# A change to a kernel

A Trainium2 kernel in raw Bass. Each change is traced through the code before it is run; then its result is given, and at the end why.

## The inputs

From the reference program:

~~~python
kernel_name = 'mk_decoder_postln_d1_seqx_r4_8a495b'
~~~

The reference program's inputs, by name, type and shape:

~~~text
x: float32 [4, 512, 256]
ctx_1024: float32 [4, 1601, 256]
L0_attn_in_proj_w: float32 [768, 256]
L0_attn_in_proj_b: float32 [768]
L0_attn_out_proj_w: float32 [256, 512]
L0_attn_out_proj_b: float32 [256]
L0_attn_dyn_w: float32 [240, 256]
L0_attn_dyn_b: float32 [240]
L0_xattn_w_q: float32 [256, 1024]
L0_xattn_w_kv: float32 [256, 2048]
L0_xattn_w_out: float32 [1024, 256]
L0_xattn_b_out: float32 [256]
L0_ffn_Wg: float32 [256, 8]
L0_ffn_W1: float32 [8, 256, 512]
L0_ffn_b1: float32 [8, 512]
L0_ffn_W2: float32 [8, 512, 256]
L0_ffn_b2: float32 [8, 256]
~~~

## The kernel

This version passes the check below. Parts that the changes do not touch are left out, as marked.

~~~python
from contextlib import ExitStack
import concourse.bass as bass
from concourse import mybir
P = 128
F32 = mybir.dt.float32
F32R = mybir.dt.float32r
U32 = mybir.dt.uint32
ALU = mybir.AluOpType
ACT = mybir.ActivationFunctionType
AX = mybir.AxisListType
B, N, E = 4, 512, 256
EC = E // P
NC = N // P
M = 1601
SH_, SD = 16, 16
TAPS, PAD_L = 15, 7
# ... lines 17 to 19 left out
MT = (M + P - 1) // P
M_LAST = M - (MT - 1) * P
CW = 402
KC0 = [0, CW, 2 * CW, M - CW]
NE, HID, TOPK = 8, 512, 2
HC = HID // P
QKV = 3 * E
DYN = SH_ * TAPS
ALLW = QKV + DYN
HALF = ALLW // 2
EPS = 1e-5
def sems(ctx, nc, names):
    return {n: ctx.enter_context(nc.semaphore(n)) for n in names.split()}
def need(eng, sem, value):
    if not isinstance(value, int) or value > 0:
        eng.wait_ge(sem, value)
def self_attention(nc, a, X, consts, loads, x1_hi, x1_lo):
    ident, ones, neghalf = consts["ident"], consts["ones"], consts["neghalf"]
    with ExitStack() as ctx:
        def sb(name, shape, dt=F32):
            return ctx.enter_context(nc.sbuf_tensor("sa_" + name, shape, dt))
        w_raw = sb("w_raw", [P, EC, ALLW])
        w_hi = sb("w_hi", [P, EC, ALLW], F32R)
        w_lo = sb("w_lo", [P, EC, ALLW], F32R)
        wv_nat = sb("wv_nat", [P, EC, E])
        dynT = sb("dynT", [P, EC, DYN])
        bv_col = sb("bv_col", [P, EC])
        bv_wide = sb("bv_wide", [P, EC, P])
        bias = sb("bias", [P, ALLW])
# ... lines 49 to 52 left out
        sel_raw, sel = sb("sel_raw", [P, P]), sb("sel", [P, P], F32R)
        bias2, bo2 = sb("bias2", [P, ALLW], F32R), sb("bo2", [P, E], F32R)
        xT = sb("xT", [P, 2, EC, B, P])
        xT_hi = sb("xT_hi", [P, 2, EC, B, P], F32R)
        xT_lo = sb("xT_lo", [P, 2, EC, B, P], F32R)
# ... lines 58 to 65 stand in the diff
        cprod = sb("cprod", [P, B, E])
        csum = sb("csum", [P, 2, E])
        cat = sb("cat", [P, B, 2 * E])
        cat_hi = sb("cat_hi", [P, 2, 2 * E], F32R)
        cat_lo = sb("cat_lo", [P, 2, 2 * E], F32R)
        y = sb("y", [P, B, E])
        st = sb("st", [P, B, 6])
        mv = sb("mv", [P, B, 2])
# ... lines 74 to 88 stand in the diff
        RSTD_AT = 2
        def run(steps, order):
            for c in range(NC + 2):
                for name in order.split():
                    step, d = steps[name[0]]
                    if (0 if d < 1 else 1) <= c + d < NC:
                        if len(name) > 1:
                            step(c + d, int(name[1:]))
                        else:
                            step(c + d)
        @block.sync
        def _(sp):
            sp.dma_start(wv_nat[:], a["w_v"].rearrange("(k p) n -> p k n", p=P)).then_inc(s["fold_in"], 16)
            sp.dma_start(dynT[:], a["dynT"].rearrange("(k p) n -> p k n", p=P)).then_inc(s["fold_in"], 16)
            sp.dma_start(bv_col[:], a["b_v"]).then_inc(s["fold_in"], 16)
            sp.dma_start(w_raw[:, :, 0:QKV], a["w_inT"].rearrange("(k p) n -> p k n", p=P)).then_inc(s["w_in"], 16)
            for c in range(NC):
# ... lines 106 to 108 left out
                    src = a["xT"].rearrange("(k p) (t c n) -> p k t c n", p=P, t=B, c=NC)[:, k, :, c, :]
                    sp.dma_start(xT[:, c % 2, k], src).then_inc(x_in[c % 2], 16)
                if c == 0:
                    sp.dma_start(bias[:, 0:QKV], a["b_in"].broadcast_to([P, QKV])).then_inc(s["b_in"], 16)
# ... lines 113 to 119 stand in the diff
                c, t = n // B, n % B
                sp.wait_ge(s["x1_hi_done"], n + 1)
                sp.dma_start(x1_hi[t][:, :, c * P:(c + 1) * P], x1s_hi[:, n % 2].bitcast(F32)).then_inc(x1_out[n % 2], 16)
                sp.wait_ge(s["x1_lo_done"], n + 1)
# ... lines 124 to 127 left out
        def _(pool):
            pool.memset(ones[:], 1.0)
            pool.memset(neghalf[:], -0.5)
            pool.memset(ident[:], 0.0).then_inc(s["pstep"], 1)
            pool.wait_ge(s["pstep"], 1)
            nc.gpsimd.affine_select(out=ident[:], in_=ident[:], compare_op=ALU.not_equal, fill=1.0, base=0,
                                    pattern=[[-1, P]], channel_multiplier=1).then_inc(s["const_ready"], 1)
            def split_x(c):
                pool.wait_ge(s["x_hi_done"], c + 1)
                nc.gpsimd.tensor_tensor(xT_lo[:, c % 2], xT[:, c % 2], xT_hi[:, c % 2].bitcast(F32),
                                        ALU.subtract).then_inc(s["x_lo_done"], 1)
            def conv(c, t):
                w = tap[:, t, :, PAD_L - t:PAD_L - t + B].rearrange("p h i -> p i h")
                for i in range(B):
                    ins = nc.gpsimd.tensor_tensor(
                        cprod[:, i].rearrange("p (h d) -> p h d", d=SD),
                        qkv[:, c % 2, i, 2 * E:3 * E].rearrange("p (h d) -> p h d", d=SD),
                        w[:, i].unsqueeze(2).broadcast_to([P, SH_, SD]), ALU.mult)
# ... lines 146 to 148 left out
                nc.gpsimd.tensor_tensor(csum[:], cprod[:, 0:2], cprod[:, 2:4], ALU.add).then_inc(s["conv_step"], 1)
                pool.wait_ge(s["conv_step"], k + 2)
                need(pool, s["cat_tr"], B * (c - 1) + t + 1)
                nc.gpsimd.tensor_tensor(cat[:, t, E:2 * E], csum[:, 0], csum[:, 1],
                                        ALU.add).then_inc(s["conv_step"], 1)
                pool.wait_ge(s["conv_step"], k + 3)
            def deviation(c):
                pool.wait_ge(s["var_ready"], c + 1)
# ... lines 157 to 166 stand in the diff
                logits = qkv[:, c % 2, :, QKV:ALLW].rearrange("p t (h k) -> p t h k", k=TAPS)
                pool.wait_ge(s["tap_max"], c + 1)
                for t in range(B):
                    ins = nc.gpsimd.tensor_tensor(tap[:, t], logits[:, t],
                                                  tmx[:, t].unsqueeze(2).broadcast_to([P, SH_, TAPS]), ALU.subtract)
                ins.then_inc(s["tap_sub"], 1)
                pool.wait_ge(s["tap_inv"], c + 1)
                for t in range(B):
                    ins = nc.gpsimd.tensor_tensor(tap[:, t], tap[:, t],
                                                  tden[:, t].unsqueeze(2).broadcast_to([P, SH_, TAPS]), ALU.mult)
                ins.then_inc(s["tap_w"], 1)
                pool.wait_ge(s["tap_w"], c + 1)
                for t in range(B):
                    conv(c, t)
                    if t == 1 and c + 2 < NC:
# ... lines 182 to 203 stand in the diff
                if t == 0:
# ... lines 205 to 227 stand in the diff
                if t == 0:
                    pe.wait_ge(s["attn_done"], c + 1)
# ... lines 230 to 239 stand in the diff
                n = B * c + t
                if n == 0:
                    pe.wait_ge(s["w_lo_done"], 3)
                    pe.wait_ge(s["bo_ready"], 1)
                pe.wait_ge(s["cat_lo_done"], n + 1)
                need(pe, s["y_ready"], n)
                for q, (cc, ww) in enumerate(((cat_hi, wo_hi), (cat_lo, wo_hi), (cat_hi, wo_lo))):
# ... lines 247 to 249 left out
                nc.tensor.matmul(ps_out[:, 0:E], sel[:], bo2[:], start=False, stop=True).then_inc(s["out_mm"], 1)
            def turn_x1(c, t):
                n = B * c + t
                pe.wait_ge(s["x1_done"], n + 1)
                need(pe, s["x1_lo_done"], n)
                for k in range(EC):
                    ins = nc.tensor.transpose(ps_x1[:, k * P:(k + 1) * P], X[:, t * NC + c, k * P:(k + 1) * P],
                                              ident[:])
                ins.then_inc(s["x1_tr"], 1)
            steps = dict(P=(project, 1), C=(turn_cat, -1), O=(project_out, -1), X=(turn_x1, -2))
            for t in range(B):
                project(0, t)
            run(steps, "C0 X0 C1 P0 X1 O0 C2 P1 P2 X2 O1 C3 X3 O2 O3 P3")
        @block.scalar
        def _(act):
            def split_x(c):
                act.wait_ge(x_in[c % 2], 16 * EC * (c // 2 + 1))
                if c >= 2:
                    act.wait_ge(s["qkv_mm"], 2 * B * (c - 1))
                nc.scalar.copy(xT_hi[:, c % 2], xT[:, c % 2]).then_inc(s["x_hi_done"], 1)
            def exp_taps(c):
                act.wait_ge(s["tap_sub"], c + 1)
                nc.scalar.activation(tap[:], tap[:], ACT.Exp).then_inc(s["tap_exp"], 1)
            def exp_scores(c):
                act.wait_ge(s["score_sub"], c + 1)
                nc.scalar.activation(sc[:], sc[:], ACT.Exp, scale=SD ** -0.5).then_inc(s["score_exp"], 1)
            def high_cat(c, t):
# ... lines 277 to 283 stand in the diff
                if n >= 2:
                    act.wait_ge(x1_out[n % 2], 32 * (n // 2))
                nc.scalar.copy(x1s_hi[:, n % 2], ps_x1[:, 0:E].rearrange("p (k n) -> p k n", k=EC))\
                    .then_inc(s["x1_hi_done"], 1)
            def take(c, t):
                n = B * c + t
                if t == 0 and c >= 2:
                    act.wait_ge(s["attn_done"], c - 1)
# ... lines 292 to 299 stand in the diff
            act.wait_ge(s["fold_evac"], 1)
            nc.scalar.copy(w_hi[:, :, QKV:ALLW], w_raw[:, :, QKV:ALLW]).then_inc(s["w_hi_done"], 1)
            act.wait_ge(s["step"], 2)
            nc.scalar.copy(sel[:], sel_raw[:])
            act.wait_ge(s["fold_evac"], 2)
# ... lines 305 to 317 stand in the diff
            def link(ins):
                done[0] += 1
                ins.then_inc(s["step"], 1)
                dve.wait_ge(s["step"], done[0])
            link(nc.vector.memset(sel_raw[:], 0.0))
            nc.vector.memset(sel_raw[0:1], 1.0)
            link(nc.vector.memset(sel_raw[32:33], 1.0))
            dve.wait_ge(s["const_ready"], 1)
            dve.wait_ge(s["fold_in"], 48)
            for ec in range(EC):
# ... lines 328 to 337 stand in the diff
                nc.vector.tensor_tensor(w_lo[:, :, cols], w_raw[:, :, cols], w_hi[:, :, cols].bitcast(F32),
                                        ALU.subtract).then_inc(s["w_lo_done"], 1)
            low = slice(32, 64)
            dve.wait_ge(s["bias_hi"], 1)
            nc.vector.tensor_tensor(bias2[low], bias[low], bias2[low].bitcast(F32), ALU.subtract)\
                .then_inc(s["bias_ready"], 1)
            def split_out(c):
# ... lines 345 to 347 left out
                nc.vector.tensor_tensor(wo_lo[:], wo_raw[:], wo_hi[:].bitcast(F32), ALU.subtract)\
                    .then_inc(s["w_lo_done"], 1)
                dve.wait_ge(s["bias_hi"], 2)
                nc.vector.tensor_tensor(bo2[low], bo[low], bo2[low].bitcast(F32), ALU.subtract)\
                    .then_inc(s["bo_ready"], 1)
            def tap_maxima(c):
                dve.wait_ge(s["qkv_ready"], 2 * B * (c + 1))
# ... lines 355 to 372 stand in the diff
                    link(nc.vector.tensor_reduce(tden[:], tap[:], AX.X, ALU.add))
# ... lines 374 to 389 stand in the diff
                                                 ALU.add))
                    need(dve, s["cat_tr"], B * c)
                    nc.vector.tensor_tensor(cat[:, :, 0:E], prod[:, :, 0:E], prod[:, :, E:2 * E], ALU.add)\
                        .then_inc(s["attn_done"], 1)
# ... lines 394 to 405 stand in the diff
                nc.vector.tensor_tensor(y[:, t], ps_out[:, 0:E], X[:, t * NC + c], ALU.add).then_inc(s["y_ready"], 1)
                dve.wait_ge(s["y_ready"], n + 1)
                ins = nc.vector.bn_stats(st[:, t], y[:, t])
                if t == B - 1:
                    link(ins)
            def statistics(c):
# ... lines 412 to 422 stand in the diff
                if n >= 2:
                    dve.wait_ge(x1_out[n % 2], 32 * (n // 2))
# ... lines 425 to 433 stand in the diff
MX_BEFORE = (0, 0, 1, 0, 0, 0, 0, 0, 0, 0, 1, 0, 1)
MX_BEHIND = (1, 1, 1, 1, 1, 1, 1, 1, 1, 1, 1, 1, 1)
def pexp_buffer(t):
# ... lines 437 to 439 left out
def first_keys(p):
    return [("K", p, 0), ("Q", p), ("K", p, 1)]
def first_round():
    steps = [("LDC",), ("LDA",), ("LDB",), ("X1",), ("WA",), ("CX", 0), ("CX", 1), ("WB",)] + first_keys(0)
    steps += [("K", 0, 2), ("K", 0, 3)]
    todo = maxima_of(0)
    for t in range(MT):
        for _ in range(2 if t < len(todo) - MT else 1):
            steps += todo.pop(0)
        steps.append(("V", t))
    for group in todo:
        steps += group
    return steps + [("SH", 0)] + first_keys(1)
def block(p, more, maxima, tail):
    steps = []
    def some(k):
        for _ in range(k):
            if maxima:
                steps.extend(maxima.pop(0))
    for t in range(MT):
        some(MX_BEFORE[t])
        steps.append(("S", p, t))
        some(MX_BEHIND[t])
        before, behind = more.get(t, ((), ()))
        steps.extend(before)
        if t % 2 == 1 and t >= 3:
            steps += [("PV", p, t - 3), ("PV", p, t - 2)]
        steps.extend(behind)
    some(len(maxima))
    steps += [("PV", p, t) for t in range(MT - 3, MT)]
    return steps + tail
def chain(p, back):
    return {3: ([("RS", p)], []), 4: ([], [("R1", p, 0)]), 5: ([], [("R1", p, 1)]), 6: ([], [("R1", p, 2)]),
            7: ([], [("R1", p, 3), ("R2", p)]), 8: ([], [("R3", p), ("R4", p)]),
# ... lines 474 to 477 left out
        for t, (before, behind) in part.items():
# ... lines 479 to 481 left out
def one_round(first=False, batch_ends=False, last=False):
    own = {1: ([], [("K", 1, 2), ("K", 1, 3)])}
    loads = {0: ([], ([] if last else [("LDB",)]) + [("LDA",)]), 10: ([], [("WA",)])}
    if batch_ends:
        loads = join(loads, {0: ([], [("LDC",)]), 2: ([], [("X1",)]), 5: ([], [("CX", 0)]), 8: ([], [("CX", 1)])})
    tail = [("SH", 1)] + ([] if last else first_keys(0))
    steps = block(0, join(own, loads, {} if first else chain(1, 1)), maxima_of(1), tail)
# ... lines 489 to 496 left out
class Count:
    def __init__(self, before, steps, prev):
        self.before, self.here, self.prev, self.jobs, self.njobs = before, {}, prev, {}, 0
        self.prologue = not prev
        self.total = {}
        for st in steps:
# ... lines 503 to 510 left out
        if st[0] in RING_JOBS:
# ... lines 512 to 521 left out
        if st in self.jobs:
# ... lines 523 to 526 left out
    def take(self, st):
# ... lines 528 to 533 left out
def walk(eng, handle):
    def run(i, steps, before, prev):
        n = Count(before, steps, prev)
        n.start()
        for st in steps:
            handle(i, n, st)
            n.take(st)
        return n
    opening = run(-1, first_round(), {}, {})
    inner, ending = one_round(), one_round(batch_ends=True)
    zero = run(0, one_round(first=True), opening.total, opening.left())
# ... lines 545 to 549 left out
    with eng.Fori(0, B - 1) as b:
        with eng.Fori(0, QUADS - 2) as j:
            run(QUADS * b + 1 + j, inner, before(3 * b + j, b), left)
        run(QUADS * b + 3, ending, before(3 * b + 2, b), left)
        run(QUADS * b + 4, inner, before(3 * b + 2, b + 1), left)
    with eng.Fori(0, QUADS - 2) as j:
        run(QUADS * (B - 1) + 1 + j, inner, before(3 * (B - 1) + j, B - 1), left)
    run(QUADS * B - 1, one_round(last=True), before(3 * B - 1, B - 1), left)
WA_W = EC * (P + P + 2 * P) + 2 * E
WB_W = EC * 2 * P
class FirstLoads:
    def __init__(self, nc, ctx):
# ... lines 562 to 571 stand in the diff
    ctx_raw, wa_raw, wb_raw = loads.ctx_raw, loads.wa_raw, loads.wb_raw
    ident, ones = consts["ident"], consts["ones"]
    with ExitStack() as ctx:
        def sb(name, shape, dt=F32):
            return ctx.enter_context(nc.sbuf_tensor("xa_" + name, shape, dt))
        ctx_hi = sb("ctx_hi", [P, EC, M], F32R)
        ctx_lo = sb("ctx_lo", [P, EC, M], F32R)
        wa_hi, wa_lo = sb("wa_hi", [P, WA_W], F32R), sb("wa_lo", [P, WA_W], F32R)
        wb_hi, wb_lo = sb("wb_hi", [P, WB_W], F32R), sb("wb_lo", [P, WB_W], F32R)
        xh, xl = sb("xh", [P, EC, N], F32R), sb("xl", [P, EC, N], F32R)
        k_hi = [sb(f"k_hi{p}", [P, M], F32R) for p in range(2)]
        k_lo = [sb(f"k_lo{p}", [P, M], F32R) for p in range(2)]
        q_hi = [sb(f"q_hi{p}", [P, N], F32R) for p in range(2)]
        q_lo = [sb(f"q_lo{p}", [P, N], F32R) for p in range(2)]
        q_neg = [sb(f"q_neg{p}", [P, N], F32R) for p in range(2)]
        row_one = sb("row_one", [P, P], F32R)
        v = sb("v", [P, MT, 4 * XD])
        pexp = sb("pexp", [P, NPB, 2, N])
        total = [sb(f"total{p}", [P, 2, N]) for p in range(2)]
        parts = sb("parts", [P, 2, NC, 4])
        negmax = sb("negmax", [P, NC, P])
        pv_sb, sums, inv, att = (sb(x, [P, N]) for x in ("pv_sb", "sums", "inv", "att"))
        att_hi, att_lo = sb("att_hi", [P, N], F32R), sb("att_lo", [P, N], F32R)
        ps_s = ctx.enter_context(nc.psum_tensor("ps_s", [P, 2, 2, N], F32))
        ps_pv = ctx.enter_context(nc.psum_tensor("ps_pv", [P, N], F32))
# ... lines 597 to 603 stand in the diff
        drained = [s[f"drained{r}"] for r in range(RING)]
        block = ctx.enter_context(nc.Block())
        def w_a(t, part, k):
            at = (k * P, EC * P + k * P, 2 * EC * P + k * 2 * P)[part]
# ... lines 608 to 628 left out
        def _(sp):
            def handle(i, n, st):
                kind = st[0]
                if n.prologue and kind in ("LDC", "LDA", "LDB"):
                    return
                if kind == "LDC":
                    need(sp, s["ctx_lo_done"], n.of("CX"))
                    sp.dma_start(ctx_raw[:], a["ctxT"][bass.ds(next_batch(i), 1)]
                                 .rearrange("b (k p) m -> p (b k) m", p=P)).then_inc(s["ctx_in"], 16)
                elif kind == "LDA":
                    need(sp, s["wa_lo_done"], n.of("WA"))
                    sp.dma_start(wa_raw[:], a["pack_a"][bass.ds(pack_at(i), 1)].rearrange("b p w -> p (b w)"))\
                        .then_inc(s["wa_in"], 16)
                elif kind == "LDB":
                    need(sp, s["wb_lo_done"], n.of("WB"))
                    sp.dma_start(wb_raw[:], a["pack_b"][bass.ds(pack_at(i), 1)].rearrange("b p w -> p (b w)"))\
                        .then_inc(s["wb_in"], 16)
                elif kind == "X1":
                    if not n.prologue:
# ... lines 648 to 654 left out
        def _(pe):
            def take_bank(n):
                r = n.slot()
                need(pe, drained[r], n.of("ring%d" % r))
# ... lines 659 to 663 left out
            def handle(i, n, st):
# ... lines 665 to 692 left out
                elif kind == "K":
                    p, c = st[1:]
                    r = take_bank(n)
                    if c == 0:
                        if p == 0:
                            pe.wait_ge(s["ctx_lo_done"], n.of("CX"))
                            pe.wait_ge(s["wa_lo_done"], n.of("WA"))
                        else:
                            pe.wait_ge(s["wb_lo_done"], n.of("WB"))
# ... lines 702 to 705 left out
                elif kind == "Q":
                    p = st[1]
                    r = take_bank(n)
                    pe.wait_ge(s["x1_in"], 32 * n.of("X1"))
# ... lines 710 to 712 left out
                elif kind == "MX":
                    p, c, h, q = st[1:]
                    r = take_bank(n)
                    kr, kc = n.job(("K", p, c))
                    pe.wait_ge(drained[kr], kc)
# ... lines 718 to 760 left out
        def _(act):
            def handle(i, n, st):
                kind = st[0]
                if kind == "S":
                    p, t = st[1:]
                    act.wait_ge(s["scores_ready"], n.of("S") + 1)
# ... lines 767 to 772 left out
                elif kind == "PV" and st[2] == MT - 1:
                    act.wait_ge(s["pv_done"], n.of("PV") + 1)
                    need(act, s["att_done"], n.of("R2"))
                    nc.scalar.copy(pv_sb[:], ps_pv[:]).then_inc(s["pv_copied"], 1)
                elif kind == "K":
# ... lines 778 to 781 left out
                    nc.scalar.copy(k_hi[p][:, KC0[c] + skip:KC0[c] + CW], ps_ring[:, r, skip:CW])\
                        .then_inc(s["k_hi_done"], 1)
                elif kind == "Q":
# ... lines 785 to 787 left out
                    nc.scalar.copy(q_hi[p][:], ps_ring[:, r, :]).then_inc(s["q_hi_done"], 1)
                elif kind == "RS":
                    r = n.slot()
                    act.wait_ge(filled[r], n.of("ring%d" % r) + 1)
                    need(act, s["inv_ready"], n.of("R1"))
                    nc.scalar.copy(sums[:], ps_ring[:, r, :]).then_inc(drained[r], 1)
                elif kind == "R3":
                    act.wait_ge(s["att_done"], n.of("R3") + 1)
                    nc.scalar.copy(att_hi[:], att[:]).then_inc(s["att_hi_done"], 1)
                elif kind == "SH":
# ... lines 798 to 800 left out
                    nc.scalar.copy(q_neg[p][:], ps_ring[:, r, :]).then_inc(drained[r], 1)
                elif kind == "V":
# ... lines 803 to 805 left out
                    nc.scalar.copy(v[0:rows(t), t, :], ps_ring[0:rows(t), r, 0:4 * XD]).then_inc(drained[r], 1)
                elif kind == "CX":
                    k = st[1]
                    act.wait_ge(s["ctx_in"], 16 * n.of("LDC"))
                    if k == 0 and not n.prologue:
                        r, c = n.job(("K", 1, 3))
                        act.wait_ge(filled[r], c)
                    nc.scalar.copy(ctx_hi[:, k], ctx_raw[:, k]).then_inc(s["ctx_hi_done"], 1)
                elif kind == "WA":
                    act.wait_ge(s["wa_in"], 16 * n.of("LDA"))
                    nc.scalar.copy(wa_hi[:], wa_raw[:]).then_inc(s["wa_hi_done"], 1)
                elif kind == "WB":
                    act.wait_ge(s["wb_in"], 16 * n.of("LDB"))
                    nc.scalar.copy(wb_hi[:], wb_raw[:]).then_inc(s["wb_hi_done"], 1)
            walk(act, handle)
        def add(pool, n, st):
# ... lines 822 to 824 left out
            need(pool, s["add_done"], n.of("ADD"))
            first = pexp[0:m, b0] if t == 1 else total[p][0:m]
            nc.gpsimd.tensor_tensor(total[p][0:m], first, pexp[0:m, buf], ALU.add).then_inc(s["add_done"], 1)
        @block.gpsimd
        def _(pool):
            def handle(i, n, st):
# ... lines 831 to 836 stand in the diff
                    nc.gpsimd.tensor_tensor(ctx_lo[:, k], ctx_raw[:, k], ctx_hi[:, k].bitcast(F32), ALU.subtract)\
                        .then_inc(s["ctx_lo_done"], 1)
                elif kind == "WA":
                    pool.wait_ge(s["wa_hi_done"], n.of("WA") + 1)
                    nc.gpsimd.tensor_tensor(wa_lo[:], wa_raw[:], wa_hi[:].bitcast(F32), ALU.subtract)\
                        .then_inc(s["wa_lo_done"], 1)
                elif kind == "WB":
                    pool.wait_ge(s["wb_hi_done"], n.of("WB") + 1)
                    nc.gpsimd.tensor_tensor(wb_lo[:], wb_raw[:], wb_hi[:].bitcast(F32), ALU.subtract)\
                        .then_inc(s["wb_lo_done"], 1)
            walk(pool, handle)
        @block.vector
        def _(dve):
# ... lines 850 to 856 left out
            def handle(i, n, st):
                kind = st[0]
                if kind == "CX" and st[1] == 1:
                    dve.wait_ge(s["ctx_hi_done"], n.of("CX") + 1)
                    nc.vector.tensor_tensor(ctx_lo[:, 1], ctx_raw[:, 1], ctx_hi[:, 1].bitcast(F32), ALU.subtract)\
                        .then_inc(s["ctx_lo_done"], 1)
                elif kind == "K":
# ... lines 864 to 868 left out
                    nc.vector.tensor_tensor(k_lo[p][:, cols], ps_ring[:, r, skip:CW],
                                            k_hi[p][:, cols].bitcast(F32), ALU.subtract).then_inc(drained[r], 1)
                elif kind == "Q":
                    p = st[1]
                    r = n.slot()
                    dve.wait_ge(s["q_hi_done"], n.of("Q") + 1)
                    nc.vector.tensor_tensor(q_lo[p][:], ps_ring[:, r, :], q_hi[p][:].bitcast(F32), ALU.subtract)\
                        .then_inc(drained[r], 1)
                elif kind == "MX":
# ... lines 878 to 880 left out
                    nc.vector.tensor_reduce(parts[:, h, q, c:c + 1], ps_ring[:, r, 0:CW], AX.X, ALU.max)\
                        .then_inc(drained[r], 1)
                elif kind == "SH":
# ... lines 884 to 886 left out
                    for h, col in ((0, 0), (1, XD)):
                        nc.vector.tensor_reduce(negmax[:, :, col:col + 1], parts[:, h], AX.X, ALU.max, negate=True)\
                            .then_inc(s["shift_ready"], 1)
                elif kind == "R1":
                    if st[2] == 0:
                        r, c = n.job(("RS", st[1]))
                        dve.wait_ge(drained[r], c)
                        need(dve, s["att_done"], n.of("R2"))
                    cs = slice(st[2] * N // 4, (st[2] + 1) * N // 4)
                    nc.vector.reciprocal(inv[:, cs], sums[:, cs]).then_inc(s["inv_ready"], 1)
                elif kind == "R2":
                    dve.wait_ge(s["inv_ready"], n.of("R1"))
                    dve.wait_ge(s["pv_copied"], n.of("R2") + 1)
                    need(dve, s["att_ready"], n.of("R4"))
                    nc.vector.tensor_tensor(att[:], pv_sb[:], inv[:], ALU.mult).then_inc(s["att_done"], 1)
                elif kind == "R4":
                    dve.wait_ge(s["att_hi_done"], n.of("R4") + 1)
                    nc.vector.tensor_tensor(att_lo[:], att[:], att_hi[:].bitcast(F32), ALU.subtract)\
                        .then_inc(s["att_ready"], 1)
# ... lines 906 to 911 stand in the diff
            walk(dve, handle)
ASG = TOPK * B * NC
NBK = B * N * TOPK // P + NE - 1
YROWS = TOPK * B * N + NBK * P
def experts(nc, a, X, consts, out):
    ident, ones, neghalf = consts["ident"], consts["ones"], consts["neghalf"]
    T = B * NC
    BF16 = mybir.dt.bfloat16
    x2 = nc.dram_tensor("x2", [B * N, E], F32, kind="Internal").ap()
    ybuf = nc.dram_tensor("ybuf", [YROWS, E], F32, kind="Internal").ap()
    with ExitStack() as ctx:
        def sb(name, shape, dt=F32):
            return ctx.enter_context(nc.sbuf_tensor("ex_" + name, shape, dt))
        WW = EC * HID + HC * E
# ... lines 926 to 933 left out
        st_, mv, rstd = sb("st", [P, T, 6]), sb("mv", [P, T, 2]), sb("rstd", [P, T])
# ... lines 935 to 944 left out
        run = sb("run", [P, NE, T])
# ... lines 946 to 968 left out
        sel = sb("sel", [P, 2, P], F32R)
        with ExitStack() as short:
            w_raw = [short.enter_context(nc.sbuf_tensor(f"ex_w_raw{p}", [P, WW + HC], F32)) for p in range(2)]
# ... lines 972 to 978 left out
        s = sems(ctx, nc, "const_in w_in0 w_in1 w_hi_done w_lo_done var_ready rstd_half rstd_ready x_done x2_out xT_tr "
# ... lines 980 to 993 left out
        def _(sp):
            sp.dma_start(wg[:], a["Wg"].rearrange("(k p) e -> p k e", p=P)).then_inc(s["const_in"], 16)
            sp.dma_start(b2_raw[:], a["b2"]).then_inc(s["const_in"], 16)
            for p in range(2):
                sp.dma_start(w_raw[p][:], pack[p]).then_inc(w_in[p], 16)
# ... lines 999 to 1002 left out
            for e in range(2, NE):
                sp.wait_ge(s["w_lo_done"], e - 1)
                sp.dma_start(w_raw[e % 2][:], pack[e]).then_inc(w_in[e % 2], 16)
# ... lines 1006 to 1011 left out
            for b in range(B):
                sp.wait_ge(s["fdone"], NC * (b + 1))
                sp.dma_start(out[b].rearrange("(t p) e -> p t e", p=P), X[:, tiles(b), :]).then_inc(s["stored"], 16)
# ... lines 1015 to 1157 left out
        def _(act):
# ... lines 1159 to 1161 left out
            def take_weights(e):
                act.wait_ge(w_in[e % 2], 16 * (e // 2 + 1))
                nc.scalar.copy(b1c[:, e], w_raw[e % 2][:, WW:WW + HC])
                nc.scalar.copy(w_hi[:, e], w_raw[e % 2][:, 0:WW]).then_inc(s["w_hi_done"], 1)
            take_weights(0)
            take_weights(1)
            for t in range(T):
                act.wait_ge(s["xT_tr"], t + 1)
                need(act, s["gate_mm"], t - 1)
                nc.scalar.copy(xT_f[:, t % 2].rearrange("p k n -> p (k n)"), ps_x[:, t % 2, 0:E]).then_inc(s["xT_done"], 1)
# ... lines 1172 to 1175 left out
            nc.scalar.copy(bx[0:NE, HID:HID + E], b2_raw[:]).then_inc(s["b_hi_done"], 1)
            act.wait_ge(s["b1_tr"], 1)
            nc.scalar.copy(bx[0:NE, 0:HID], ps_y[0:NE, 1, :]).then_inc(s["b_hi_done"], 1)
            def take_x(q):
                act.wait_ge(s["xb_tr"], q + 1)
                need(act, s["h_mm"], q - 1)
                nc.scalar.copy(xb_hi[:, q % 2], ps_x[:, q % 2, 0:E]).then_inc(s["xb_hi_done"], 1)
                need(act, s["y_mm"], q - 1)
                nc.scalar.copy(sel[:, q % 2], pick[:, q:q + 1].bitcast(F32).broadcast_to([P, P])).then_inc(s["sel_done"], 1)
            def take_h(q):
                act.wait_ge(s["h_mm"], q + 1)
                need(act, s["h_tr"], q - 1)
                nc.scalar.copy(h_f[:, q % 2], ps_h[:, q % 2]).then_inc(s["h_copied"], 1)
# ... lines 1189 to 1200 left out
        def _(dve):
            done = [0]
            def link(ins):
                done[0] += 1
                ins.then_inc(s["step"], 1)
                dve.wait_ge(s["step"], done[0])
            nc.vector.memset(zero[:], 0.0).then_inc(s["zero_set"], 1)
            def statistics(t0, sem):
# ... lines 1209 to 1214 left out
            def normalise(t0, sem):
                for t in range(t0, t0 + NC):
                    nc.vector.tensor_scalar(X[:, t], X[:, t], mv[:, t, 0:1], rstd[:, t:t + 1],
                                            ALU.subtract, ALU.mult).then_inc(sem, 1)
# ... lines 1219 to 1228 left out
            nc.vector.tensor_tensor(probs[:], logits, over_experts(gred[:]), ALU.subtract).then_inc(s["gate_sub"], 1)
# ... lines 1230 to 1247 left out
            nc.vector.tensor_tensor(mask[:], hot[:, 0], hot[:, 1], ALU.add).then_inc(s["mask_ready"], 1)
# ... lines 1249 to 1281 left out
            nc.vector.tensor_scalar(val_q[:, :, 0], one_q[:], col[:], None, ALU.mult).then_inc(s["val_done"], 1)
# ... lines 1283 to 1307 left out
            nc.vector.tensor_tensor(bx[LO:LO + NE, 0:HID], ps_y[0:NE, 1, :], bx[0:NE, 0:HID].bitcast(F32),
                                    ALU.subtract).then_inc(s["b_ready"], 1)
            nc.vector.tensor_tensor(bx[LO:LO + NE, HID:HID + E], b2_raw[:], bx[0:NE, HID:HID + E].bitcast(F32),
                                    ALU.subtract).then_inc(s["b_ready"], 1)
# ... lines 1312 to 1348 left out
def build(nc, a, out):
    with ExitStack() as ctx:
        X = ctx.enter_context(nc.sbuf_tensor("X", [P, B * NC, E], F32))
# ... lines 1352 to 1354 left out
        with ExitStack() as early:
            loads = FirstLoads(nc, early)
# ... lines 1357 to 1402 left out
~~~

## The check

Each version is built for the chip and then run in the instruction-level simulator with its race detector on. The run must end, and the outputs must be finite and agree with the reference within bounds. A version can fail by a data race, a semaphore race, a deadlock, NaN or inf, wrong values, a read of memory that it has not written, or a refusal by the build. The simulator fills memory that was never written with NaN and refuses most reads of bytes that still belong to an earlier tile.

## Change 1, to the kernel above

~~~diff
--- before.py
+++ after.py
@@ -58,8 +58,6 @@
         qkv = sb("qkv", [P, 2, B, ALLW])
         prod = sb("prod", [P, B, B * E])
         sc = sb("sc", [P, B, B, SH_])
-        mx = sb("mx", [P, B, SH_])
-        den = sb("den", [P, B, SH_])
         tap = sb("tap", [P, B, SH_, TAPS])
         tmx = sb("tmx", [P, B, SH_])
         tden = sb("tden", [P, B, SH_])
@@ -74,15 +72,19 @@
         rstd = sb("rstd", [P, B])
         x1s_hi = sb("x1s_hi", [P, 2, EC, P], F32R)
         x1s_lo = sb("x1s_lo", [P, 2, EC, P], F32R)
-        xbo = sb("xbo", [P, E])
-        ps_qkv = ctx.enter_context(nc.psum_tensor("ps_qkv", [P, 2, 2, 512], F32))
-        ps_cat = ctx.enter_context(nc.psum_tensor("ps_cat", [P, 2, 512], F32))
+        shift = sb("shift", [P, B])
+        ps_qkv = ctx.enter_context(nc.psum_tensor("ps_qkv", [P, 2, 512], F32))
+        ps_cat = ctx.enter_context(nc.psum_tensor("ps_cat", [P, 512], F32))
+        ps_q = ctx.enter_context(nc.psum_tensor("ps_q", [P, B, E], F32))
+        ps_w = ctx.enter_context(nc.psum_tensor("ps_w", [P, 512], F32))
+        wgt = ps_w[:, 0:B * B * SH_].rearrange("p (t i h) -> p t i h", t=B, i=B)
+        mx, den = (ps_w[:, (B + j) * B * SH_:(B + j + 1) * B * SH_].rearrange("p (t h) -> p t h", t=B) for j in range(2))
         ps_out = ctx.enter_context(nc.psum_tensor("ps_out", [P, 512], F32))
         ps_x1 = ctx.enter_context(nc.psum_tensor("ps_x1", [P, 512], F32))
         s = sems(ctx, nc, "fold_in w_in b_in wo_in res_in x_in0 x_in1 const_ready fold_mm fold_evac w_hi_done w_lo_done x_hi_done x_lo_done "
                           "qkv_mm qkv_ready score_sub score_exp tap_max tap_sub tap_exp tap_inv tap_w conv_step "
                           "conv_done attn_done cat_tr cat_hi_done cat_lo_done out_mm var_ready rstd_half rstd_done bias_hi bias_ready bo_ready "
-                          "x1_done y_ready x1_tr x1_hi_done x1_lo_done x1_out0 x1_out1 step pstep")
+                          "q_ready q_used shift_half shift_done x1_done y_ready x1_tr x1_hi_done x1_lo_done x1_out0 x1_out1 step pstep")
         x_in = [s["x_in0"], s["x_in1"]]
         x1_out = [s["x1_out0"], s["x1_out1"]]
         block = ctx.enter_context(nc.Block())
@@ -113,7 +115,6 @@
                     sp.dma_start(bias[:, QKV:ALLW], a["b_dyn"].broadcast_to([P, DYN])).then_inc(s["b_in"], 16)
                     sp.dma_start(X[:], a["x"].rearrange("(t p) e -> p t e", p=P)).then_inc(s["res_in"], 16)
                     sp.dma_start(bo[:], a["b_o"].broadcast_to([P, E])).then_inc(s["res_in"], 16)
-                    sp.dma_start(xbo[:], a["b_xo"].broadcast_to([P, E])).then_inc(s["res_in"], 16)
                     sp.dma_start(wo_raw[:], a["w_oT"].rearrange("(k p) n -> p k n", p=P)).then_inc(s["wo_in"], 16)
             loads.start(sp, a)
             for n in range(NC * B):
@@ -157,10 +158,10 @@
                 nc.gpsimd.tensor_scalar(rstd[:], mv[:, :, 1], EPS, None, ALU.add).then_inc(s["rstd_half"], 1)
                 pool.wait_ge(s["rstd_half"], c + 1)
                 nc.gpsimd.tensor_tensor(rstd[:], rstd[:], neghalf[:, 0:B], ALU.pow).then_inc(s["rstd_done"], 1)
-            def add_output_bias(c):
-                for t in range(B):
-                    pool.wait_ge(s["x1_tr"], B * c + t + 1)
-                    nc.gpsimd.tensor_tensor(X[:, t * NC + c], X[:, t * NC + c], xbo[:], ALU.add)
+                nc.gpsimd.tensor_scalar(shift[:], mv[:, :, 0], -1.0, None, ALU.mult).then_inc(s["shift_half"], 1)
+                pool.wait_ge(s["rstd_done"], c + 1)
+                pool.wait_ge(s["shift_half"], c + 1)
+                nc.gpsimd.tensor_tensor(shift[:], shift[:], rstd[:], ALU.mult).then_inc(s["shift_done"], 1)
             split_x(0)
             split_x(1)
             for c in range(NC):
@@ -182,22 +183,18 @@
                         split_x(c + 2)
                     if t == RSTD_AT and c >= 1:
                         deviation(c - 1)
-                if c >= 2:
-                    add_output_bias(c - 2)
             deviation(NC - 1)
-            add_output_bias(NC - 2)
-            add_output_bias(NC - 1)
         @block.tensor
         def _(pe):
             pe.wait_ge(s["fold_in"], 48)
             for kc in range(EC):
                 for ec in range(EC):
-                    ins = nc.tensor.matmul(ps_qkv[:, 0, kc, 0:DYN], wv_nat[:, ec, kc * P:(kc + 1) * P], dynT[:, ec],
+                    ins = nc.tensor.matmul(ps_qkv[:, kc, 0:DYN], wv_nat[:, ec, kc * P:(kc + 1) * P], dynT[:, ec],
                                            start=ec == 0, stop=ec == EC - 1)
             ins.then_inc(s["fold_mm"], 1)
             pe.wait_ge(s["step"], 3)
             for ec in range(EC):
-                ins = nc.tensor.matmul(ps_qkv[:, 1, 0, 0:DYN], bv_wide[:, ec], dynT[:, ec],
+                ins = nc.tensor.matmul(ps_w[:, 0:DYN], bv_wide[:, ec], dynT[:, ec],
                                        start=ec == 0, stop=ec == EC - 1)
             ins.then_inc(s["fold_mm"], 1)
             def project(c, t):
@@ -205,23 +202,23 @@
                     pe.wait_ge(s["x_lo_done" if c > 0 else "x_hi_done"], c + 1)
                 n = B * c + t
                 for h in range(2):
-                    if n < 2:
+                    if n == 0:
                         pe.wait_ge(s["fold_evac"], 2)
                         pe.wait_ge(s["w_hi_done"], h + 1)
                     else:
-                        pe.wait_ge(s["qkv_ready"], 2 * (n - 2) + h + 1)
+                        pe.wait_ge(s["qkv_ready"], 2 * (n - 1) + h + 1)
                     for q, (xx, ww) in enumerate(((xT_hi, w_hi), (xT_lo, w_hi), (xT_hi, w_lo))):
-                        if n < 2 and q == 1:
+                        if n == 0 and q == 1:
                             pe.wait_ge(s["x_lo_done"], c + 1)
-                        if n < 2 and q == 2:
+                        if n == 0 and q == 2:
                             pe.wait_ge(s["w_lo_done"], h + 1)
                         for k in range(EC):
-                            nc.tensor.matmul(ps_qkv[:, n % 2, h, 0:HALF], xx[:, c % 2, k, t],
+                            nc.tensor.matmul(ps_qkv[:, h, 0:HALF], xx[:, c % 2, k, t],
                                                    ww[:, k, h * HALF:(h + 1) * HALF],
                                                    start=q == 0 and k == 0, stop=False)
-                    if n < 2:
+                    if n == 0:
                         pe.wait_ge(s["bias_ready"], 1)
-                    nc.tensor.matmul(ps_qkv[:, n % 2, h, 0:HALF], sel[:], bias2[:, h * HALF:(h + 1) * HALF],
+                    nc.tensor.matmul(ps_qkv[:, h, 0:HALF], sel[:], bias2[:, h * HALF:(h + 1) * HALF],
                                      start=False, stop=True).then_inc(s["qkv_mm"], 1)
             def turn_cat(c, t):
                 n = B * c + t
@@ -230,10 +227,9 @@
                     if c == 0:
                         pe.wait_ge(s["const_ready"], 1)
                 pe.wait_ge(s["conv_step"], 3 * (n + 1))
-                if n >= 2:
-                    pe.wait_ge(s["cat_lo_done"], n - 1)
+                need(pe, s["cat_lo_done"], n)
                 for j in range(2 * EC):
-                    ins = nc.tensor.transpose(ps_cat[:, n % 2, j * P:(j + 1) * P], cat[:, t, j * P:(j + 1) * P],
+                    ins = nc.tensor.transpose(ps_cat[:, j * P:(j + 1) * P], cat[:, t, j * P:(j + 1) * P],
                                               ident[:])
                 ins.then_inc(s["cat_tr"], 1)
             def project_out(c, t):
@@ -277,7 +273,7 @@
                 n = B * c + t
                 act.wait_ge(s["cat_tr"], n + 1)
                 need(act, s["out_mm"], n - 1)
-                nc.scalar.copy(cat_hi[:, n % 2], ps_cat[:, n % 2]).then_inc(s["cat_hi_done"], 1)
+                nc.scalar.copy(cat_hi[:, n % 2], ps_cat[:]).then_inc(s["cat_hi_done"], 1)
             def high_x1(c, t):
                 n = B * c + t
                 act.wait_ge(s["x1_tr"], n + 1)
@@ -292,8 +288,17 @@
                     act.wait_ge(s["conv_step"], 3 * B * (c - 1))
                 for h in range(2):
                     act.wait_ge(s["qkv_mm"], 2 * n + h + 1)
-                    nc.scalar.copy(qkv[:, c % 2, t, h * HALF:(h + 1) * HALF], ps_qkv[:, n % 2, h, 0:HALF])\
+                    nc.scalar.copy(qkv[:, c % 2, t, h * HALF:(h + 1) * HALF], ps_qkv[:, h, 0:HALF])\
                         .then_inc(s["qkv_ready"], 1)
+            def give_queries(c):
+                act.wait_ge(s["qkv_ready"], 2 * B * (c + 1))
+                need(act, s["q_used"], c)
+                nc.scalar.copy(ps_q[:], qkv[:, c % 2, :, 0:E]).then_inc(s["q_ready"], 1)
+            def normalise(c):
+                act.wait_ge(s["shift_done"], c + 1)
+                for t in range(B):
+                    nc.scalar.activation(X[:, t * NC + c], y[:, t], ACT.Identity, bias=shift[:, t:t + 1], scale=rstd[:, t:t + 1])\
+                        .then_inc(s["x1_done"], 1)
             act.wait_ge(s["w_in"], 16)
             nc.scalar.copy(w_hi[:, :, 0:QKV], w_raw[:, :, 0:QKV]).then_inc(s["w_hi_done"], 1)
             split_x(0)
@@ -305,13 +310,15 @@
             nc.scalar.copy(bias2[:], bias[:]).then_inc(s["bias_hi"], 1)
             for t in range(B):
                 take(0, t)
+            give_queries(0)
             split_x(1)
             act.wait_ge(s["wo_in"], 16)
             nc.scalar.copy(wo_hi[:], wo_raw[:]).then_inc(s["w_hi_done"], 1)
-            act.wait_ge(s["res_in"], 48)
+            act.wait_ge(s["res_in"], 32)
             nc.scalar.copy(bo2[:], bo[:]).then_inc(s["bias_hi"], 1)
-            steps = dict(P=(take, 1), C=(high_cat, -1), X=(high_x1, -2), T=(exp_taps, 0), E=(exp_scores, 0), S=(split_x, 2))
-            run(steps, "C0 X0 C1 X1 C2 T P0 X2 E P1 C3 S X3 P2 P3")
+            steps = dict(P=(take, 1), C=(high_cat, -1), X=(high_x1, -2), T=(exp_taps, 0), E=(exp_scores, 0), S=(split_x, 2),
+                         Q=(give_queries, 1), N=(normalise, -1))
+            run(steps, "C0 X0 C1 X1 C2 T P0 X2 E P1 C3 S X3 P2 P3 Q N")
         @block.vector
         def _(dve):
             done = [0]
@@ -328,10 +335,10 @@
                 ins = nc.vector.tensor_scalar(bv_wide[:, ec], ones[:], bv_col[:, ec:ec + 1], None, ALU.mult)
             link(ins)
             dve.wait_ge(s["fold_mm"], 1)
-            nc.vector.tensor_copy(w_raw[:, :, QKV:ALLW], ps_qkv[:, 0, :, 0:DYN]).then_inc(s["fold_evac"], 1)
+            nc.vector.tensor_copy(w_raw[:, :, QKV:ALLW], ps_qkv[:, :, 0:DYN]).then_inc(s["fold_evac"], 1)
             dve.wait_ge(s["fold_mm"], 2)
             dve.wait_ge(s["b_in"], 32)
-            nc.vector.tensor_tensor(bias[:, QKV:ALLW], bias[:, QKV:ALLW], ps_qkv[:, 1, 0, 0:DYN],
+            nc.vector.tensor_tensor(bias[:, QKV:ALLW], bias[:, QKV:ALLW], ps_w[:, 0:DYN],
                                     ALU.add).then_inc(s["fold_evac"], 1)
             for part, cols in enumerate((slice(0, QKV), slice(QKV, ALLW))):
                 dve.wait_ge(s["w_hi_done"], part + 1)
@@ -355,18 +362,20 @@
                 logits = qkv[:, c % 2, :, QKV:ALLW].rearrange("p t (h k) -> p t h k", k=TAPS)
                 nc.vector.tensor_reduce(tmx[:], logits, AX.X, ALU.max).then_inc(s["tap_max"], 1)
             def attend(c, part):
-                q, k, v = (qkv[:, c % 2, :, j * E:(j + 1) * E] for j in range(3))
+                k, v = (qkv[:, c % 2, :, j * E:(j + 1) * E] for j in (1, 2))
                 if part == 0:
                     need(dve, s["attn_done"], c)
+                    dve.wait_ge(s["q_ready"], c + 1)
                     for t in range(B):
                         ins = nc.vector.tensor_tensor(prod[:, t].rearrange("p (i e) -> p i e", e=E), k,
-                                                      q[:, t].unsqueeze(1).broadcast_to([P, B, E]), ALU.mult)
-                    link(ins)
+                                                      ps_q[:, t].unsqueeze(1).broadcast_to([P, B, E]), ALU.mult)
+                    ins.then_inc(s["q_used"], 1)
+                    dve.wait_ge(s["q_used"], c + 1)
                 elif part == 1:
                     link(nc.vector.tensor_reduce(sc[:].rearrange("p t i h -> p (t i h)"),
                                                  prod[:].rearrange("p t (g d) -> p (t g) d", d=SD), AX.X, ALU.add))
-                    link(nc.vector.tensor_reduce(mx[:], sc[:].rearrange("p t i h -> p t h i"), AX.X, ALU.max))
-                    nc.vector.tensor_tensor(sc[:], sc[:], mx[:].unsqueeze(2).broadcast_to([P, B, B, SH_]),
+                    link(nc.vector.tensor_reduce(mx, sc[:].rearrange("p t i h -> p t h i"), AX.X, ALU.max))
+                    nc.vector.tensor_tensor(sc[:], sc[:], mx.unsqueeze(2).broadcast_to([P, B, B, SH_]),
                                             ALU.subtract).then_inc(s["score_sub"], 1)
                 elif part == 2:
                     dve.wait_ge(s["tap_exp"], c + 1)
@@ -374,16 +383,16 @@
                     nc.vector.reciprocal(tden[:], tden[:]).then_inc(s["tap_inv"], 1)
                 elif part == 3:
                     dve.wait_ge(s["score_exp"], c + 1)
-                    link(nc.vector.tensor_reduce(den[:], sc[:].rearrange("p t i h -> p t h i"), AX.X, ALU.add))
-                    link(nc.vector.reciprocal(den[:], den[:]))
-                    link(nc.vector.tensor_tensor(sc[:], sc[:], den[:].unsqueeze(2).broadcast_to([P, B, B, SH_]),
+                    link(nc.vector.tensor_reduce(den, sc[:].rearrange("p t i h -> p t h i"), AX.X, ALU.add))
+                    link(nc.vector.reciprocal(den, den))
+                    link(nc.vector.tensor_tensor(wgt, sc[:], den.unsqueeze(2).broadcast_to([P, B, B, SH_]),
                                                  ALU.mult))
                 elif part == 4:
                     for t in range(B):
                         ins = nc.vector.tensor_tensor(
                             prod[:, t].rearrange("p (i h d) -> p i h d", h=SH_, d=SD),
                             v.rearrange("p i (h d) -> p i h d", d=SD),
-                            sc[:, t].unsqueeze(3).broadcast_to([P, B, SH_, SD]), ALU.mult)
+                            wgt[:, t].unsqueeze(3).broadcast_to([P, B, SH_, SD]), ALU.mult)
                     link(ins)
                 else:
                     link(nc.vector.tensor_tensor(prod[:, :, 0:2 * E], prod[:, :, 0:2 * E], prod[:, :, 2 * E:4 * E],
@@ -394,12 +403,12 @@
             def low_cat(c, t):
                 n = B * c + t
                 dve.wait_ge(s["cat_hi_done"], n + 1)
-                nc.vector.tensor_tensor(cat_lo[:, n % 2], ps_cat[:, n % 2], cat_hi[:, n % 2].bitcast(F32),
+                nc.vector.tensor_tensor(cat_lo[:, n % 2], ps_cat[:], cat_hi[:, n % 2].bitcast(F32),
                                         ALU.subtract).then_inc(s["cat_lo_done"], 1)
             def residual(c, t):
                 n = B * c + t
                 if n == 0:
-                    dve.wait_ge(s["res_in"], 48)
+                    dve.wait_ge(s["res_in"], 32)
                 elif t == 0:
                     dve.wait_ge(s["x1_done"], n)
                 dve.wait_ge(s["out_mm"], n + 1)
@@ -412,11 +421,6 @@
                 for t in range(B):
                     ins = nc.vector.bn_aggr(mv[:, t], st[:, t])
                 ins.then_inc(s["var_ready"], 1)
-            def normalise(c):
-                dve.wait_ge(s["rstd_done"], c + 1)
-                for t in range(B):
-                    nc.vector.tensor_scalar(X[:, t * NC + c], y[:, t], mv[:, t, 0:1], rstd[:, t:t + 1],
-                                            ALU.subtract, ALU.mult).then_inc(s["x1_done"], 1)
             def low_x1(c, t):
                 n = B * c + t
                 dve.wait_ge(s["x1_hi_done"], n + 1)
@@ -425,9 +429,9 @@
                 nc.vector.tensor_tensor(x1s_lo[:, n % 2], ps_x1[:, 0:E].rearrange("p (k n) -> p k n", k=EC),
                                         x1s_hi[:, n % 2].bitcast(F32), ALU.subtract).then_inc(s["x1_lo_done"], 1)
             steps = dict(W=(split_out, 0), A=(attend, 0), M=(tap_maxima, 1), C=(low_cat, -1), R=(residual, -1),
-                         V=(statistics, -1), N=(normalise, -1), X=(low_x1, -2))
+                         V=(statistics, -1), X=(low_x1, -2))
             tap_maxima(0)
-            run(steps, "A0 X0 C0 C1 A1 A2 X1 R0 C2 A3 W X2 R1 C3 X3 R2 A4 R3 V A5 M N")
+            run(steps, "A0 X0 C0 C1 A1 A2 X1 R0 C2 A3 W X2 R1 C3 X3 R2 A4 R3 V A5 M")
 RING = 3
 RING_JOBS = ("K", "Q", "MX", "SH", "V", "RS", "OP")
 NPB = 7
@@ -562,10 +566,12 @@
         self.ctx_raw, self.wa_raw, self.wb_raw = (
             ctx.enter_context(nc.sbuf_tensor(n, shape, F32))
             for n, shape in (("ctx_raw", [P, EC, M]), ("wa_raw", [P, WA_W]), ("wb_raw", [P, WB_W])))
-        self.sems = sems(ctx, nc, "ctx_in wa_in wb_in")
+        self.xbo = ctx.enter_context(nc.sbuf_tensor("xbo", [P, E], F32))
+        self.sems = sems(ctx, nc, "ctx_in wa_in wb_in xbo_in")
     def start(self, sp, a):
         sp.dma_start(self.ctx_raw[:], a["ctxT"][0].rearrange("(k p) m -> p k m", p=P))\
             .then_inc(self.sems["ctx_in"], 16)
+        sp.dma_start(self.xbo[:], a["b_xo"].broadcast_to([P, E])).then_inc(self.sems["xbo_in"], 16)
         sp.dma_start(self.wa_raw[:], a["pack_a"][QUADS - 1]).then_inc(self.sems["wa_in"], 16)
         sp.dma_start(self.wb_raw[:], a["pack_b"][QUADS - 1]).then_inc(self.sems["wb_in"], 16)
 def cross_attention(nc, a, X, consts, loads, x1_hi, x1_lo):
@@ -597,7 +603,7 @@
         ps_ring = ctx.enter_context(nc.psum_tensor("ps_ring", [P, RING, 512], F32))
         s = sems(ctx, nc, "ones_set zero_set scores_ready exp_done pv_done add_done pv_copied att_ready "
                           "k_hi_done q_hi_done shift_ready x1_in ctx_hi_done ctx_lo_done "
-                          "wa_hi_done wa_lo_done wb_hi_done wb_lo_done att_done att_hi_done filled0 filled1 filled2 "
+                          "wa_hi_done wa_lo_done wb_hi_done wb_lo_done att_done att_hi_done bias_added filled0 filled1 filled2 "
                           "drained0 drained1 drained2 inv_ready")
         s.update(loads.sems)
         filled = [s[f"filled{r}"] for r in range(RING)]
@@ -831,6 +837,12 @@
                 kind = st[0]
                 if kind == "PV" and st[2] >= 1:
                     add(pool, n, st)
+                elif kind == "V" and st[1] == 0 and n.prologue:
+                    pool.wait_ge(s["xbo_in"], 16)
+                    for b in range(B):
+                        ins = nc.gpsimd.tensor_tensor(X[:, b * NC:(b + 1) * NC], X[:, b * NC:(b + 1) * NC],
+                                                      loads.xbo[:].unsqueeze(1).broadcast_to([P, NC, E]), ALU.add)
+                    ins.then_inc(s["bias_added"], 1)
                 elif kind == "CX" and st[1] == 0:
                     k = st[1]
                     pool.wait_ge(s["ctx_hi_done"], n.of("CX") + 1)
@@ -906,6 +918,8 @@
                 elif kind == "OP":
                     p, j, back = st[1:]
                     r = n.slot()
+                    if isinstance(i, int) and i == 0:
+                        dve.wait_ge(s["bias_added"], 1)
                     dve.wait_ge(filled[r], n.of("ring%d" % r) + 1)
                     xs = X[:, bass.ds((i - back) // QUADS * NC + 2 * j, 2), :].rearrange("p t e -> p (t e)")
                     nc.vector.tensor_tensor(xs, ps_ring[:, r, :], xs, ALU.add).then_inc(drained[r], 1)
~~~

### Trace

1. Hunks in order.
 - SBUF `mx` and `den` are dropped.
 - `xbo` leaves self-attention and `shift` [P,4] is added. `ps_qkv` becomes [P,2,512] and `ps_cat` [P,512]. `ps_q` [P,4,256] and `ps_w` [P,512] are new, with `wgt`, `mx`, `den` as views of `ps_w`. New semaphores: `q_ready q_used shift_half shift_done`.
 - The sync queue loses the `xbo` load (`res_in` now reaches 32).
 - Pool: `add_output_bias` is removed and `deviation` also makes `shift`.
 - PE: the fold writes `ps_qkv[:, kc]` and `ps_w`; `project` uses one buffer and waits `2 * (n - 1) + h + 1`; `turn_cat` waits `cat_lo_done` n.
 - ACT: `high_cat` and `take` lose `n % 2`; `give_queries` and `normalise` are added; the order string gains `Q N`.
 - DVE: fold evacuation, `attend`, `low_cat` and `residual` are edited; `normalise` is removed.
 - `FirstLoads` gains `xbo` and `xbo_in`. Cross-attention gains `bias_added`, a Pool add at V 0 of the prologue, and a DVE wait at OP.

2. PSUM space. `ps_qkv` takes 2 banks, `ps_cat` 1, `ps_q` 4*256*4 = 4096 bytes = 2, `ps_w` 1, `ps_out` 1, `ps_x1` 1. The sum is 8 banks of 8. In `ps_w`, `wgt` is columns 0..255, `mx` 256..319 and `den` 320..383, all inside 512.

3. Operand legality. Does a Vector instruction read two PSUM tensors? `k` times `ps_q`: one. `sc` minus `mx`: one. `sc` times `den` into `wgt`: one input. `v` times `wgt`: one. `reciprocal(den, den)`: one. Per the Trainium skill's PSUM page, a VectorE instruction may take one PSUM tensor input, and its PSUM writes need 4-byte dtypes; all of these are F32. Pool's added instructions touch only `mv`, `rstd`, `shift`, `X` and `xbo`, which are SBUF.

4. `ps_q` handover. `give_queries(c)` waits `need(act, s["q_used"], c)`, and `attend(c,0)` waits `q_ready` c+1, then raises `q_used` to c+1. For c=0 the write is unguarded and first. For c=1, ACT waits q_used 1, given by A0 in DVE trip 0. Both directions are ordered, banks included.

5. Fold. The second group writes `ps_w[:, 0:DYN]`, and DVE reads it after `fold_mm` 2. `project(0,0)` waits `fold_evac` 2 before overwriting `ps_qkv`. DVE's later writes of `mx` and `wgt` come long after that matmul. For n=1 the dropped weight and bias waits are covered by PE having passed them at n=0.

6. `shift` and `rstd`. In `deviation(c)`, Pool waits `rstd_done` c+1 and `shift_half` c+1 before the product, and ACT waits `shift_done` c+1. Can `deviation(c)` overwrite `shift` while `normalise(c-1)` reads it? `residual(c,0)` waits `x1_done` 4c, which is all of `normalise(c-1)`; `var_ready` c+1 comes only after that. The same chain protects `mv` and `y`.

7. Now the single `ps_qkv` buffer against the queue orders. PE order is unchanged: "C0 X0 C1 P0 X1 O0 C2 P1 P2 X2 O1 C3 X3 O2 O3 P3". ACT order: "C0 X0 C1 X1 C2 T P0 X2 E P1 C3 S X3 P2 P3 Q N". Formerly `project` n needed `take` n-2; now it needs `take` n-1. `take` n raises `qkv_ready` to 2n+1 and then 2n+2. Can any PE step that must precede an ACT step be waiting on that step's successor?

8. Opening and trip 0. PE runs `project(0,0..3)` and ACT runs `take(0,0..3)` in alternation. In trip 0 only P on PE (d=1, so `project(1,t)`) is active. PE P1 (n=5) needs 9, from ACT P0; PE P2 (n=6) needs 11, from ACT P1 after E; E needs DVE A1, which hangs on nothing later in PE. This trip runs.

9. Trip 1. C and O join with chunk 0, while X is inactive (c-2 = -1). PE C0, C1, P0, O0, C2, P1: P1 (n=9) needs 17, from ACT P0, behind C2 and T. ACT C2 needs PE C2, which is already issued earlier. PE P2 (n=10) needs 19, from ACT P1 behind E. E needs DVE A1, behind DVE C0 and C1, which need ACT C0 and C1. PE C1 needs `cat_lo_done` 1, from DVE C0. T needs Pool's `tap_sub`, from the maxima made by M in trip 0. No cycle.

10. Trip 2. `run` admits X because c-2 = 0, and admits P because c+1 = 3 < 4. PE reaches P0 (n=12, needs 23 and 24, from take(2,3) in trip 1). P1 (n=13) needs 25 from ACT P0, `take(3,0)`, which stands before ACT X2. P2 is `project(3,2)`, n=14: `pe.wait_ge(s["qkv_ready"], 2 * (n - 1) + h + 1)` gives 27 for h=0. The 27th increment is the first half of `take(3,1)`, ACT step P1.

11. ACT between P0 and P1 holds X2, `high_x1(0,2)`: n=2, `act.wait_ge(s["x1_tr"], n + 1)` asks for 3. `x1_tr` is raised once per `turn_x1`. PE has issued X0 and X1 by then, so the value is 2. The third comes from PE X2, which stands directly behind P2 in the PE order.

12. Does something else break the circle? `qkv_ready` is incremented only in `take`, and 26 is the value after `take(3,0)`. `x1_tr` is incremented only in `turn_x1`. PE P2 waits for ACT P1, ACT P1 is behind ACT X2, ACT X2 waits for PE X2, and PE X2 is behind PE P2. The orders are fixed per queue, so the circle closes on every schedule. Under the earlier rule n=14 needed only 25, from ACT P0, and did not meet this.

13. Remaining places. `res_in` is 2 loads, 32, matching both waits. `xbo_in` is one load, 16. Pool's `X` add raises `bias_added` once, and DVE waits for it in round 0 before its first OP. The `xbo_in` wait, the `X` add and the `bias_added` wait lie after the hang. Whether the x1 readers finish before the `X` add depends on the block boundary between phases. `xbo` adds 1 KiB to cross-attention; the SBUF total cannot be formed because lines are left out.

14. Weighing. No operand rule or bank total was found broken, and the new handovers of `ps_q`, `ps_w` and `shift` close. The fault in steps 10 to 12 is certain and is met in trip 2 of self-attention, before cross-attention starts. The forecast is a deadlock, with PE at `qkv_ready` >= 27 and ACT at `x1_tr` >= 3.

Verdict before the run: it deadlocks (chance of passing: 3 in 100).

### Result

The version deadlocked.

~~~text
DeadlockException: Deadlock detected!
simulate(): machine quiescent with 39 timeline(s) still parked — deadlock:
  core 0 I-1199: parked on SemWait { wait: SyncWait { sync_type: semaphore, id: 146, ant_name: Some("x1_tr"), wait_mode: sem_ge_imm, wait_value: Some(3), wait_reg: None }, receive_overhead_ns: 4 }
  core 0 I-1460: parked on SemWait { wait: SyncWait { sync_type: semaphore, id: 121, ant_name: Some("score_exp"), wait_mode: sem_ge_imm, wait_value: Some(3), wait_reg: None }, receive_overhead_ns: 7 }
  core 0 I-306: parked on SemWait { wait: SyncWait { sync_type: semaphore, id: 134, ant_name: Some("var_ready"), wait_mode: sem_ge_imm, wait_value: Some(2), wait_reg: None }, receive_overhead_ns: 35 }
  core 0 I-764: parked on SemWait { wait: SyncWait { sync_type: semaphore, id: 119, ant_name: Some("qkv_ready"), wait_mode: sem_ge_imm, wait_value: Some(27), wait_reg: None }, receive_overhead_ns: 29 }
[cut]
~~~

## Trying a fix

Steps 10 to 12 found this: I-1199, `x1_tr` 3, is ACT at X2; I-764, `qkv_ready` 27, is PE at P2. The cut message agrees. A repair must issue PE's X2 before P2; `x1_lo_done` already allows it, and ACT's order stays.

~~~diff
--- before.py
+++ after.py
@@ -256,5 +256,5 @@
             for t in range(B):
                 project(0, t)
-            run(steps, "C0 X0 C1 P0 X1 O0 C2 P1 P2 X2 O1 C3 X3 O2 O3 P3")
+            run(steps, "C0 X0 C1 P0 X1 O0 C2 P1 X2 P2 O1 C3 X3 O2 O3 P3")
         @block.scalar
         def _(act):
~~~

PE X2 needs only `x1_lo_done` from DVE X1, which waits through A2 for ACT T, before ACT P0. ACT then passes X2, E and P1, and PE P2 starts. ACT C3 needs PE O1 and C3, neither behind ACT P2; PE P3 follows ACT P2. Counts and space are unchanged. The remaining risk is cross-attention, hidden so far, above all the moved `X` add and partly unprinted OP order. That risk looks small. Chance of passing: 88 in 100.

The patched version passed the check.

The run confirms that self-attention no longer deadlocks and cross-attention reaches the end; the patched version was not run on a chip. The patch cures the fault by order alone. It gives up issuing P2 ahead of X2. Moving ACT's X2 behind P1 would be another place, untried, so the forecast's "must issue PE's X2 before P2" is too strong. The forecast's "needs only `x1_lo_done`" is false: `turn_x1` also has `pe.wait_ge(s["x1_done"], n + 1)`, met by `normalise(0)` one trip earlier.

## Why change 1 failed

Each queue issues its waits in the written order, as `run` lays them out, so two queues stop for good when each waits for a step behind the other's head. Before the change the second `ps_qkv` buffer protected these lines: n = 14 asked only for 25 and, for h = 1, 26, both of which ACT's P0 gives.

A chip would hang too (not run): the Trainium skill's page on debugging hangs names unsatisfiable semaphore waits as a cause.

The trace in hindsight. The trace's forecast was right, and steps 10 to 12 decided it; they hold. Step 13 left open the SBUF total, for left-out lines, and whether the x1 readers finish before Pool's add to `X`. The failing build reached simulation, so space did not refuse it. The patched version keeps the `xbo` add unchanged and no race was reported there, which settles nothing about the chip.

To carry over. When a double buffer is cut to one and the producer's wait moves from n - 2 to n - 1, walk both engines' fixed step orders through every trip, including the first in which the most delayed step (here X) runs beside the producer, and check that nothing ahead of the needed consumer step waits, itself or through another engine, on a producer step placed later.
